# A change to a kernel

A Trainium2 kernel in Tile for eight cores. Each change is traced through the code before it is run; then its result is given, and at the end why.

## The reference

~~~python
import numpy as np
import jax
import jax.numpy as jnp
def _softmax(x, axis=-1):
    return jax.nn.softmax(x, axis=axis)
def _gelu(x):
    return jax.nn.gelu(x, approximate=True)
def _silu(x):
    return jax.nn.silu(x)
def _sigmoid(x):
    return jax.nn.sigmoid(x)
def _layernorm(x, axis=-1, eps=1e-05):
    m = jnp.mean(x, axis=axis, keepdims=True)
    v = jnp.var(x, axis=axis, keepdims=True)
    return (x - m) / jnp.sqrt(v + eps)
def _scatter_add(tgt, idx, src, axis=0):
    return tgt.at[idx].add(src)
def _segment_sum(src, seg, n):
    return jax.ops.segment_sum(src, seg, n)
kernel_name = 'mk_xattn_seq_d1_seqx_r4_17b4b7'
def setup_float32(seed: int=0):
    np.random.seed(seed)
    _w = jnp.asarray
    def _rec_inputs():
        import jax
        import jax.numpy as jnp
        _rk = jax.random.key(0)
        x = -0.000719 + 1.001 * jax.random.normal(jax.random.fold_in(_rk, 1), (8, 512, 320), jnp.float32)
        _lenS = 512 - jax.random.randint(jax.random.fold_in(_rk, 7), (8,), 0, max(1, 512 // 4) + 1, jnp.int32)
        _lenS2 = 512 - jax.random.randint(jax.random.fold_in(_rk, 8), (8,), 0, max(1, 512 // 4) + 1, jnp.int32)
        _ctx_2048P = jax.random.normal(jax.random.fold_in(_rk, 11), (8, 16, 512), jnp.float32)
        _ctx_2048c = jax.random.dirichlet(jax.random.fold_in(_rk, 511), 0.3 * jnp.ones((16,), jnp.float32), (8, 512))
        _ctx_2048t = jnp.einsum('bsk,bkd->bsd', _ctx_2048c, _ctx_2048P)
        _ctx_2048t = _ctx_2048t * jax.lax.rsqrt(jnp.mean(jnp.square(_ctx_2048t)) + 1e-12) * 0.953939
        ctx_2048 = 0.00257118 + 0.99863 * (_ctx_2048t + 0.3 * jax.random.normal(jax.random.fold_in(_rk, 611), (8, 512, 512), jnp.float32))
        fside_S_0 = jax.random.uniform(jax.random.fold_in(_rk, 12), (512,), jnp.float32, 0.0, 0.999706)
        return (x, ctx_2048, fside_S_0)
    x, ctx_2048, fside_S_0 = _rec_inputs()
    def _L0_xattn_setup():
        import jax, jax.numpy as jnp
        import numpy as np
        HEADS = 20
        NUM_TOKENS = 4
        IP_SCALE = 1.0
        SEM_SCALE = 0.5
        RESCALE = 1.0
        EPS = 1e-12
        def _l2norm(x, axis=-1):
            n = jnp.sqrt(jnp.sum(x * x, axis=axis, keepdims=True))
            return x / jnp.maximum(n, EPS)
        key = jax.random.key(0)
        ks = jax.random.split(key, 10)
        B, S, C = (2, 256, 320)
        T, E = (81, 512)
        inp = {'hidden_states': jax.random.normal(ks[0], (B, S, C), jnp.float32), 'encoder_hidden_states': jax.random.normal(ks[1], (B, T, E), jnp.float32), 'spatial_mask': jax.random.uniform(ks[2], (S,), jnp.float32), 'W_q': jax.random.normal(ks[3], (C, C), jnp.float32) * C ** (-0.5), 'W_k': jax.random.normal(ks[4], (E, C), jnp.float32) * E ** (-0.5), 'W_v': jax.random.normal(ks[5], (E, C), jnp.float32) * E ** (-0.5), 'W_k_ip': jax.random.normal(ks[6], (E, C), jnp.float32) * E ** (-0.5), 'W_v_ip': jax.random.normal(ks[7], (E, C), jnp.float32) * E ** (-0.5), 'W_out': jax.random.normal(ks[8], (C, C), jnp.float32) * C ** (-0.5), 'b_out': jnp.zeros((C,), jnp.float32)}
        return inp
    _L0_xattn_all = _L0_xattn_setup()
    _L0_xattn_in = {k: v for k, v in _L0_xattn_all.items() if k in ('W_q', 'W_k', 'W_v', 'W_k_ip', 'W_v_ip', 'W_out', 'b_out')}
    del _L0_xattn_all
    return {'x': x, 'ctx_2048': ctx_2048, 'fside_S_0': fside_S_0, 'L0_xattn_W_q': _L0_xattn_in['W_q'], 'L0_xattn_W_k': _L0_xattn_in['W_k'], 'L0_xattn_W_v': _L0_xattn_in['W_v'], 'L0_xattn_W_k_ip': _L0_xattn_in['W_k_ip'], 'L0_xattn_W_v_ip': _L0_xattn_in['W_v_ip'], 'L0_xattn_W_out': _L0_xattn_in['W_out'], 'L0_xattn_b_out': _L0_xattn_in['b_out']}
def reference_float32(x, ctx_2048, fside_S_0, L0_xattn_W_q, L0_xattn_W_k, L0_xattn_W_v, L0_xattn_W_k_ip, L0_xattn_W_v_ip, L0_xattn_W_out, L0_xattn_b_out):
    import jax
    import jax.numpy as jnp
    def _L0_xattn_ref(hidden_states, encoder_hidden_states, spatial_mask, W_q, W_k, W_v, W_k_ip, W_v_ip, W_out, b_out):
        import jax, jax.numpy as jnp
        import numpy as np
        HEADS = 20
        NUM_TOKENS = 4
        IP_SCALE = 1.0
        SEM_SCALE = 0.5
        RESCALE = 1.0
        EPS = 1e-12
        def _l2norm(x, axis=-1):
            n = jnp.sqrt(jnp.sum(x * x, axis=axis, keepdims=True))
            return x / jnp.maximum(n, EPS)
        B, S, C = hidden_states.shape
        H = HEADS
        Dh = C // H
        attn_scale = Dh ** (-0.5)
        residual = hidden_states
        text_ehs = encoder_hidden_states[:, :-NUM_TOKENS]
        ip_ehs = encoder_hidden_states[:, -NUM_TOKENS:]
        def heads(x):
            return x.reshape(B, -1, H, Dh).transpose(0, 2, 1, 3)
        q = heads(hidden_states @ W_q)
        k_t = heads(text_ehs @ W_k)
        v_t = heads(text_ehs @ W_v)
        scores_t = jnp.einsum('bhsd,bhtd->bhst', q, k_t) * attn_scale
        probs_t = jax.nn.softmax(scores_t, axis=-1)
        text_out = jnp.einsum('bhst,bhtd->bhsd', probs_t, v_t)
        text_out = text_out.transpose(0, 2, 1, 3).reshape(B, S, C)
        k_ip = heads(ip_ehs @ W_k_ip)
        v_ip = heads(ip_ehs @ W_v_ip)
        attn_scores = jnp.einsum('bhsd,bhnd->bhsn', q, k_ip) * attn_scale
        qsem = jnp.einsum('bhst,bte->bhse', probs_t, text_ehs)
        qsem = _l2norm(qsem)
        ip_n = _l2norm(ip_ehs)
        sem = jnp.einsum('bhse,bne->bhsn', qsem, ip_n)
        sem = jax.lax.stop_gradient(sem)
        fused = attn_scores + SEM_SCALE * sem
        probs_ip = jax.nn.softmax(fused, axis=-1)
        probs_ip = probs_ip * spatial_mask[None, None, :, None]
        ip_out = jnp.einsum('bhsn,bhnd->bhsd', probs_ip, v_ip)
        ip_out = ip_out.transpose(0, 2, 1, 3).reshape(B, S, C)
        out = text_out + IP_SCALE * ip_out
        out = out @ W_out + b_out
        out = out + residual
        return out / RESCALE
    x = _L0_xattn_ref(x, ctx_2048, fside_S_0, L0_xattn_W_q, L0_xattn_W_k, L0_xattn_W_v, L0_xattn_W_k_ip, L0_xattn_W_v_ip, L0_xattn_W_out, L0_xattn_b_out)
    return x
_drawn_inputs = setup_float32
def setup_float32(seed=0):
    import zlib
    import numpy as np
    out = dict(_drawn_inputs(seed))
    spreads = {'L0_xattn_b_out': (0.0, 0.1)}
    factors = {}
    for name, (base, spread) in spreads.items():
        noise = np.random.default_rng([zlib.crc32(name.encode()), seed]).standard_normal(out[name].shape)
        drawn = base * np.exp(spread * noise) if base else spread * noise
        out[name] = jnp.asarray(drawn.astype(out[name].dtype))
    for name, factor in factors.items():
        out[name] = (out[name] * factor).astype(out[name].dtype)
    return out
def setup_inputs():
    return {k: jnp.asarray(v).astype(jnp.bfloat16) for k, v in setup_float32(0).items()}
def reference(**inputs):
    out = reference_float32(**{k: v.astype(jnp.float32) for k, v in inputs.items()})
    return jax.tree.map(lambda v: v.astype(jnp.bfloat16), out)
~~~

## The kernel

This version passes the check below.

~~~python
import numpy as np
import ml_dtypes
import concourse.bass as bass
from concourse import mybir
from concourse.masks import make_identity
from contextlib import ExitStack
from concourse.libnrt import PhysicalAddress, get_dma_mask_from_physical, logical_to_physical_core_id
F32 = mybir.dt.float32
BF = mybir.dt.bfloat16
I32 = mybir.dt.int32
ACT = mybir.ActivationFunctionType
ALU = mybir.AluOpType
AX = mybir.AxisListType
ENG = mybir.EngineType
HEADS = [0, 2, 4, 6, 1, 3, 5, 7, 8, 10, 12, 14, 9, 11, 13, 15, 16, 18, 17, 19]
BLK = [0, 0, 1, 1, 2]
SLOT = [h if h < 8 else (h + 4 if h < 16 else h - 8) for h in range(20)]
QORD = [0, 1, 4, 2, 3]
WCH = [0, 2, 1]
TK = [128, 128, 128, 124]
NU = 20
GUARD_STEP = 5
GROUPS = {1: (0,), 2: (1,), 3: (2,), 5: (3, 4), 7: (5, 6), 10: (7, 8, 9), 12: (10, 11), 15: (12, 13, 14), 18: (15, 16, 17)}
BOUND2 = 120.0 ** 2
FULLSUM = (7, 8, 10, 12, 13, 15, 16)
RCAP = 1e12 / 2.0 ** 10
def input_shard_spec():
    return {
        "x": (("core_a", "core_b", "hbm"), None, None),
        "ctx_2048": (("core_a", "core_b", "hbm"), None, None),
    }
def _const():
    ind = np.zeros((128, 32), np.float32)
    mq = np.zeros((128, 5, 20), np.float32)
    mv = np.zeros((128, 3, 32), np.float32)
    par = np.zeros((128, 5), np.float32)
    one = np.zeros((128, 5), np.float32)
    for p in range(128):
        ind[p, p // 32] = 1.0
        for blk in range(3):
            c = blk * 128 + (p if blk < 2 else p % 64)
            if blk < 2 or p < 64:
                sl = SLOT[c // 16]
                mv[p, blk, 16 + sl if sl < 12 else sl - 12] = 1
        g, odd = p // 32, (p // 16) % 2
        for quad in range(5):
            want = quad % 2 if quad < 4 else (0 if g < 2 else 1)
            par[p, quad] = 1.0 if odd == want else 0.0
            if odd == want:
                mq[p, quad, SLOT[HEADS[quad * 4 + g]]] = 1
            one[p, quad] = 1.0 if (odd != want and p % 16 == 0) else 0.0
    f = np.concatenate([mq.reshape(128, 100), mv.reshape(128, 96), par, one], 1)
    return ind.astype(ml_dtypes.bfloat16), f.astype(np.float32)
def kernel(tc, ins, outs):
    nc = tc.nc
    with ExitStack() as st:
        _body(tc, nc, ins, outs[0], st)
def _body(tc, nc, ins, out, st):
    x, ctx, fs = ins["x"], ins["ctx_2048"], ins["fside_S_0"]
    Wq, Wk, Wv = ins["L0_xattn_W_q"], ins["L0_xattn_W_k"], ins["L0_xattn_W_v"]
    Wki, Wvi = ins["L0_xattn_W_k_ip"], ins["L0_xattn_W_v_ip"]
    Wo, bo = ins["L0_xattn_W_out"], ins["L0_xattn_b_out"]
    b_np, f_np = _const()
    b_d = nc.inline_tensor(b_np, name="c_ident")
    f_d = nc.inline_tensor(f_np, name="c_masks")
    PS = bass.MemoryType.PSUM
    pe, dve, act, pool = nc.tensor, nc.vector, nc.scalar, nc.gpsimd
    cst = st.enter_context(tc.tile_pool(name="cst", bufs=1))
    wk = st.enter_context(tc.tile_pool(name="wk", bufs=3))
    fw = st.enter_context(tc.tile_pool(name="fw", bufs=2))
    def ct(shape, dt, name):
        return cst.tile(shape, dt, name=name)
    ctx_sb = ct([128, 4, 512], BF, "ctx_sb")
    x_sb = ct([128, 4, 384], BF, "x_sb")
    wq_sb = ct([128, 3, 384], BF, "wq_sb")
    wk_sb = ct([128, 4, 384], BF, "wk_sb")
    wvg_sb = ct([128, 4, 324], BF, "wvg_sb")
    wki_sb = ct([128, 4, 384], BF, "wki_sb")
    wvi_sb = ct([128, 4, 384], BF, "wvi_sb")
    wf_sb = ct([128, 4, 320], BF, "wf_sb")
    fs_sb = ct([128, 4], BF, "fs_sb")
    ind = ct([128, 32], BF, "ind")
    ident = ct([128, 128], BF, "ident")[:]
    fm = ct([128, 206], F32, "fm")
    ctxT = ct([128, 4, 512], BF, "ctxT")
    xT = ct([128, 3, 512], BF, "xT")
    qM = ct([128, 4, 5, 128], BF, "qM")
    kM = ct([128, 5, 512], BF, "kM")
    sq = ct([128, 2, 5, 512], BF, "sq")
    R = ct([128, 20, 128], BF, "R")
    W = ct([128, 5, 128], BF, "W")
    M = ct([128, 4, 512], BF, "M")
    VG = ct([128, 4, 20, 32], BF, "VG")
    E21 = ct([128, 32], BF, "E21")
    ones = ct([128, 128], BF, "ones")
    warm = ct([128, 512], BF, "warm")
    kbd = ct([128, 5, 20, 4], BF, "kbd")
    vbd = ct([128, 3, 32, 4], BF, "vbd")
    ipkv = ct([128, 2, 3, 4], F32, "ipkv")
    ipsq = ct([128, 4, 4], BF, "ipsq")
    ipr = ct([128, 4], F32, "ipr")
    fs32 = ct([128, 4], F32, "fs32")
    gm = ct([128, 8], F32, "gm")
    gm4 = ct([128, 1], BF, "gm4")
    okb = ct([128, 2], BF, "okb")
    cnt = ct([1, 4], F32, "cnt")
    flag = ct([1, 1], I32, "flag")
    zp = ct([128, 4, 512], BF, "zprev")
    Fs = [ct([128, 512], BF, "F%d" % i) for i in range(2)]
    def r4(w):
        return w.rearrange("(k p) c -> p k c", p=128)
    sy, sc_ = nc.sync, nc.scalar
    act.preload_act_table_set("natural_log_exp_and_others")
    for tb in range(4):
        sy.dma_start(ctx_sb[:, tb, :], ctx[0, tb * 128:(tb + 1) * 128, :])
    make_identity(nc, ident)
    pool.dma_start(fm[:], f_d[:, :])
    pool.dma_start(ind[:], b_d[:, :])
    sy.dma_start(x_sb[:, :, 0:320], r4(x[0]))
    sy.dma_start(wk_sb[:, :, 0:320], r4(Wk[:, :]))
    sy.dma_start(wq_sb[:, 0:2, 0:320], r4(Wq[0:256, :]))
    sy.dma_start(wq_sb[0:64, 2, 0:320], Wq[256:320, :])
    sy.dma_start(wvg_sb[:, :, 0:320], r4(Wv[:, :]))
    dve.memset(warm[:], 0.0)
    pool.memset(x_sb[:, :, 320:384], 0.0)
    pool.memset(wq_sb[64:128, 2, 0:320], 0.0)
    pool.memset(ones[:], 1.0)
    pool.memset(E21[:], 0.0)
    pool.memset(E21[:, 21:22], 1.0)
    pool.memset(VG[:, :, :, 21:32], 0.0)
    pool.memset(VG[:, :, :, 16:17], 1.0)
    pool.memset(wf_sb[:, 1, :], 0.0)
    pool.memset(wf_sb[:, 3, :], 0.0)
    pool.memset(W[:], 0.0)
    Wr = W[:].rearrange("p q (g r) -> p q g r", g=4)
    for quad in range(5):
        for want, gs in (((quad % 2, slice(0, 4)),) if quad < 4 else ((0, slice(0, 2)), (1, slice(2, 4)))):
            r = 16 * (1 - want)
            pool.memset(Wr[:, quad, gs, r:r + 1], -1.0)
    pool.memset(zp[:], 0.0)
    pool.memset(gm[:], 0.0)
    pool.memset(gm4[:], 0.0)
    evb = [ct([128, 8, 320], BF, "ev%d" % i) for i in range(2)]
    for F in Fs:
        pool.memset(F[:, 240:256], 0.0)
        pool.memset(F[:, 240:241], 1.0)
        pool.memset(F[:, 416:512], 0.0)
    sy.dma_start(wki_sb[:, :, 0:320], r4(Wki[:, :]))
    sy.dma_start(wvi_sb[:, :, 0:320], r4(Wvi[:, :]))
    sy.dma_start(wf_sb[:, 0, :], Wo[0:128, :])
    sy.dma_start(wf_sb[:, 2, :], Wo[128:256, :])
    sy.dma_start(wf_sb[0:64, 1, :], Wo[256:320, :])
    sy.dma_start(wf_sb[112:113, 1, :], bo[:].rearrange("(o c) -> o c", o=1))
    sy.dma_start(fs_sb[:], fs[:].rearrange("(k p) -> p k", p=128))
    for w in (wk_sb, wq_sb, wki_sb, wvi_sb):
        pool.tensor_copy(w[:, :, 320:384], w[:, :, 256:320])
    yp = st.enter_context(tc.tile_pool(name="yp", bufs=3, space=PS))
    op = st.enter_context(tc.tile_pool(name="op", bufs=1, space=PS))
    evs = [0]
    def evac(o, i):
        evs[0] += 1
        (dve.tensor_copy if evs[0] % 2 else act.copy)(o, i)
    def k_mm(blk, t):
        for kc in range(4):
            pe.matmul(t[:], wk_sb[:, kc, blk * 128:(blk + 1) * 128], ctxT[:, kc, :], start=kc == 0, stop=kc == 3)
    def q_mm(blk, t):
        for kc in range(3):
            pe.matmul(t[:], wq_sb[:, kc, blk * 128:(blk + 1) * 128], xT[:, kc, :], start=kc == 0, stop=kc == 2)
    def k_of(blk, t, engs, mm=True):
        if mm:
            k_mm(blk, t)
        for q, e in zip([q for q in range(5) if BLK[q] == blk], engs):
            p, o = fm[:, 196 + q:197 + q], fm[:, 201 + q:202 + q]
            if e is dve:
                dve.tensor_scalar(kM[:, q, :], t[:], p, o, ALU.mult, ALU.add)
            else:
                act.activation(kM[:, q, :], t[:], ACT.Identity, bias=o, scale=p)
            pool.tensor_tensor(sq[:, 0, q, :], kM[:, q, :], kM[:, q, :], ALU.mult)
    def q_of(blk, t, engs):
        q_mm(blk, t)
        tv = t[:].rearrange("p (b s) -> p b s", b=4)
        for q, e in zip([q for q in range(5) if BLK[q] == blk], engs):
            p = fm[:, 196 + q:197 + q]
            if e is dve:
                dve.tensor_scalar(qM[:, :, q, :], tv, p, None, ALU.mult)
            else:
                act.mul(qM[:, :, q, :], tv, p)
            sv = sq[:, 1, q, :].rearrange("p (b s) -> p b s", b=4)
            pool.tensor_tensor(sv, qM[:, :, q, :], qM[:, :, q, :], ALU.mult)
    def ytile(shape, dt=F32):
        return yp.tile(shape, dt, name="y", tag="y")
    def gram(j):
        n = 128 * (j + 1)
        t = ytile([128, 512])
        for ec in range(4):
            pe.matmul(t[:, :n], ctxT[:, ec, j * 128:(j + 1) * 128], ctxT[:, ec, 0:n], start=ec == 0, stop=ec == 3)
        def diag():
            (act.copy if j == 1 else dve.tensor_copy)(M[:, j, n - 128:n], t[:, n - 128:n])
        def off():
            if j:
                act.mul(M[:, j, 0:n - 128], t[:, 0:n - 128], 2.0)
        return diag, off
    def ipnorm_a():
        dve.tensor_tensor(ipsq[:], ctxT[:, :, 508:512], ctxT[:, :, 508:512], ALU.mult)
        dve.tensor_copy(wvg_sb[:, :, 320:324], ctxT[:, :, 508:512])
    def ipnorm_b():
        t = ytile([128, 4])
        for ec in range(4):
            pe.matmul(t[:], ones[:], ipsq[:, ec, :], start=ec == 0, stop=ec == 3)
        dve.tensor_scalar(ipr[:], t[:], 1e-24, float(2.0 ** 20), ALU.max, ALU.mult)
    def ipnorm_c():
        act.activation(ipr[:], ipr[:], ACT.Ln)
        act.activation(ipr[:], ipr[:], ACT.Exp, scale=-0.5)
    def ipnorm_d():
        dve.tensor_scalar(ipr[:], ipr[:], float(2.0 ** 21), None, ALU.mult)
    def vg(tb):
        t = ytile([128, 324]) if tb else op.tile([128, 324], F32, name="O", tag="O")
        for ec in range(4):
            pe.matmul(t[:], ctxT[:, ec, tb * 128:(tb + 1) * 128], wvg_sb[:, ec, :], start=ec == 0, stop=ec == 3)
        act.copy(VG[:, tb, 0:16, 0:16].rearrange("p (b a g) d -> p b a g d", b=2, a=2),
                 t[:, 0:256].rearrange("p (b g a d) -> p b a g d", b=2, g=4, a=2))
        act.copy(VG[:, tb, 16:20, 0:16].rearrange("p (a g) d -> p a g d", a=2),
                 t[:, 256:320].rearrange("p (g a d) -> p a g d", g=2, a=2))
        dve.tensor_tensor(VG[:, tb, :, 17:21], t[:, 320:324].unsqueeze(1).broadcast_to([128, 20, 4]),
                          ipr[:].unsqueeze(1).broadcast_to([128, 20, 4]), ALU.mult)
    def ipw_a():
        dve.tensor_copy(fs32[:], fs_sb[:])
        t = ytile([128, 2, 3, 4])
        for z, w in enumerate((wki_sb, wvi_sb)):
            for blk in range(3):
                for ec in range(4):
                    pe.matmul(t[:, z, blk, :], w[:, ec, blk * 128:blk * 128 + 128], ctxT[:, ec, 508:512],
                              start=ec == 0, stop=ec == 3)
        act.copy(ipkv[:], t[:])
        for z, blk in enumerate(BLK):
            pool.tensor_tensor(kbd[:, z, :, :], fm[:, z * 20:z * 20 + 20].unsqueeze(2).broadcast_to([128, 20, 4]),
                               ipkv[:, 0, blk, :].unsqueeze(1).broadcast_to([128, 20, 4]), ALU.mult)
        for blk in range(3):
            off = 100 + blk * 32
            pool.tensor_tensor(vbd[:, blk, :, :], fm[:, off:off + 32].unsqueeze(2).broadcast_to([128, 32, 4]),
                               ipkv[:, 1, blk, :].unsqueeze(1).broadcast_to([128, 32, 4]), ALU.mult)
    def ipw_b():
        t = ytile([128, 320])
        for kc in range(3):
            pe.matmul(t[:], vbd[:, kc, :, :].rearrange("p u n -> p (u n)"), wf_sb[:, WCH[kc], :], start=kc == 0, stop=kc == 2)
        act.copy(wf_sb[0:32, 3, :], t[0:32, :])
        act.copy(wf_sb[64:112, 1, :], t[64:112, :])
    P, Z = {}, {}
    def stiles():
        return [sp.tile([128, 2, 512], F32, name="S%d" % i, tag="S%d" % i) for i in range(2)]
    def scores_at(kq_, qq_, pt):
        S = stiles()
        for tb in range(4):
            for g in range(4):
                pe.matmul(S[g // 2][:, g % 2, tb * 128:(tb + 1) * 128], kq_(32 * g, tb), qq_(32 * g),
                          start=True, stop=True, tile_position=(32 * g, 0))
        for hf in range(2):
            act.activation(pt[:, 2 * hf:2 * hf + 2, :, :].rearrange("p g t s -> p g (t s)"), S[hf][:], ACT.Exp, scale=0.25)
    def sq_of(u):
        return u // 5, QORD[u % 5]
    def scores(u):
        sb, quad = sq_of(u)
        if u not in P:
            P[u] = wk.tile([128, 4, 4, 128], BF, name="P", tag="P", bufs=6)
        scores_at(lambda r, tb: kM[r:r + 32, quad, tb * 128:(tb + 1) * 128], lambda r: qM[r:r + 32, sb, quad, :], P[u])
    def Y_at(p, z, i, cs=((0, 4),), via_act=False, dst=None):
        m = TK[i]
        for c, e in cs:
            w = e - c
            y = dst if dst is not None else ytile([128, w, 128])
            for j in range(i, 4):
                k = TK[j]
                pe.matmul(y[:m, :, :], M[:k, j, i * 128:i * 128 + m], p[:k, c:e, j, :], start=j == i, stop=j == 3)
            zv = z[:m, i, :].rearrange("p (g s) -> p g s", g=4)[:, c:e, :]
            if via_act:
                ysb = fw.tile([128, w, 128], BF, name="ysb", tag="ysb")
                act.copy(ysb[:m, :, :], y[:m, :, :])
                pool.tensor_tensor(zv, ysb[:m, :, :], p[:m, c:e, i, :], ALU.mult)
            else:
                dve.tensor_tensor(zv, y[:m, :, :], p[:m, c:e, i, :], ALU.mult)
    def zadd(z, a, b, e):
        m = TK[b]
        e.tensor_tensor(z[:m, a, :], z[:m, a, :], z[:m, b, :], ALU.add)
    def Y(u, i, *args, **kw):
        if u not in Z:
            Z[u] = wk.tile([128, 4, 512], BF, name="Z", tag="Z", bufs=5)
        Y_at(P[u], Z[u], i, *args, **kw)
    def outp_mm(o, p, z, v, zs):
        for j in range(4):
            k = TK[j]
            for g in range(4):
                pe.matmul(o[32 * g:32 * g + 32, :], v(k, j, g), p[:k, g, j, :],
                          start=j == 0, stop=False, tile_position=(0, 32 * g))
        for j in zs:
            for g in range(4):
                pe.matmul(o[32 * g:32 * g + 32, :], E21[:TK[j], :], z[:TK[j], j, g * 128:(g + 1) * 128],
                          start=False, stop=j == zs[-1], tile_position=(0, 32 * g))
    def outp_at(p, z, v, r, zs):
        o = op.tile([128, 128], F32, name="O", tag="O")
        outp_mm(o, p, z, v, zs)
        act.copy(r, o[:])
    def rix(sb, quad):
        if sb == 0:
            return QORD.index(quad)
        return sb * 5 + (quad if sb < 3 else QORD.index(quad))
    def outp(us):
        n = len(us)
        o = op.tile([128, n, 128], F32, name="O", tag="O")
        lo = min(rix(*sq_of(u)) for u in us)
        for u in us:
            sb, quad = sq_of(u)
            outp_mm(o[:, rix(sb, quad) - lo, :], P[u], Z[u], lambda k, j, g: VG[:k, j, quad * 4 + g, :], (0, 2, 3) if u in (1, 2) else (0,) if u in FULLSUM else (0, 2))
        act.copy(R[:, lo:lo + n, :], o[:])
    fin = {}
    U4 = "p (u n) -> p u n"
    def bc(a, n):
        return a.unsqueeze(2).broadcast_to([128, a.shape[1], n])
    def fin0(sb):
        d = fin[sb] = {}
        n = d["n"] = 20 if sb < 3 else 12
        t = ytile([128, 20, 32], BF) if sb < 3 else op.tile([128, 20, 32], BF, name="O", tag="O")
        for quad in QORD if sb < 3 else QORD[0:3]:
            b, a = divmod(quad, 2)
            if quad < 4:
                dst = t[:, b * 12:b * 12 + 8, :].rearrange("p (g a) r -> p a g r", a=2)[:, a]
            else:
                dst = t[:, 8:12, :].rearrange("p (g a) r -> p a g r", a=2)
            pe.transpose(dst, R[:, rix(sb, quad), :], ident)
        T = d["T"] = fw.tile([128, 20, 32], BF, name="Tt", tag="Tt")
        act.copy(T[:, 0:n, :], t[:, 0:n, :])
        d["sc"] = fw.tile([128, 8, 20], F32, name="sc", tag="sc")
        d["big"] = fw.tile([128, 4, 20, 4], F32, name="big", tag="big")
    def fin0b(sb, i=None):
        d = fin[sb]
        i = ytile([128, 80])[:] if i is None else i
        for quad in range(5):
            pe.matmul(i, qM[:, sb, quad, :], kbd[:, quad, :, :].rearrange("p u n -> p (u n)"),
                      start=quad == 0, stop=quad == 4)
        ips = d["ips"] = fw.tile([128, 80], F32, name="ips", tag="ips")
        act.copy(ips[:], i)
    def sl(sb):
        d = fin[sb]
        n = d["n"]
        return d, n, [d["sc"][:, i, 0:n] for i in range(8)], [d["big"][:, i, 0:n, :] for i in range(4)]
    def fin1(sb):
        d, n, (rden, n2, r, w, mx, sm, rs, rd2), _ = sl(sb)
        T, F = d["T"], Fs[sb % 2]
        dve.reciprocal(rden, T[:, 0:n, 16])
        dve.scalar_tensor_tensor(rd2, rden, float(2.0 ** 20), rden, ALU.mult, ALU.mult)
        dve.scalar_tensor_tensor(n2, T[:, 0:n, 21], 1e-30, rd2, ALU.max, ALU.mult)
        pool.tensor_tensor(F[:, 0:192].rearrange(U4, u=12), T[:, 0:12, 0:16], bc(rden[:, 0:12], 16), ALU.mult)
        if n > 12:
            pool.tensor_tensor(F[:, 256:384].rearrange(U4, u=8), T[:, 12:20, 0:16], bc(rden[:, 12:20], 16), ALU.mult)
    def fin1b(sb):
        d, n, (rden, n2, r, w, mx, sm, rs, rd2), _ = sl(sb)
        act.activation(r, n2, ACT.Ln)
        act.activation(r, r, ACT.Exp, scale=-0.5)
    def fin2(sb):
        fin2x(sb, dve)
        fin2y(sb)
    def fin2x(sb, e):
        d, n, (rden, n2, r, w, mx, sm, rs, rd2), (sem, f1, ee, _) = sl(sb)
        if e is dve:
            dve.scalar_tensor_tensor(w, r, RCAP, rden, ALU.min, ALU.mult)
        else:
            e.tensor_scalar(w, r, RCAP, None, ALU.min)
            e.tensor_tensor(w, w, rden, ALU.mult)
        e.tensor_tensor(sem, d["T"][:, 0:n, 17:21], bc(w, 4), ALU.mult)
        e.tensor_scalar(sem, sem, 2.0, -2.0, ALU.min, ALU.max)
        e.tensor_tensor(f1, sem, d["ips"][:, 0:4 * n].rearrange(U4, u=n), ALU.add)
    def fin2y(sb):
        d, n, (rden, n2, r, w, mx, sm, rs, rd2), (sem, f1, ee, _) = sl(sb)
        dve.tensor_reduce(mx, f1, AX.X, ALU.max)
        dve.tensor_tensor(f1, f1, bc(mx, 4), ALU.subtract)
    def fin2b(sb):
        d, n, (rden, n2, r, w, mx, sm, rs, rd2), (sem, f1, ee, _) = sl(sb)
        act.activation(ee, f1, ACT.Exp, scale=0.25)
    def fin3(sb):
        fin3x(sb)
        fin3y(sb)
    def fin3x(sb):
        fin3s(sb)
        fin3r(sb)
    def fin3s(sb):
        d, n, (rden, n2, r, w, mx, sm, rs, rd2), (sem, f1, ee, pr) = sl(sb)
        dve.tensor_reduce(sm, ee, AX.X, ALU.add)
    def fin3r(sb):
        d, n, (rden, n2, r, w, mx, sm, rs, rd2), _ = sl(sb)
        dve.reciprocal(rs, sm)
    def fin3y(sb, e=None):
        d, n, (rden, n2, r, w, mx, sm, rs, rd2), (sem, f1, ee, pr) = sl(sb)
        F = Fs[sb % 2]
        parts = [(F[:, 192:240], 0, 12), (F[:, 384:416], 12, 20)][:1 if n == 12 else 2]
        if e is pool:
            pool.tensor_scalar(rs, rs, fs32[:, sb:sb + 1], None, ALU.mult)
        for f, a, b in parts:
            f = f.rearrange(U4, u=b - a)
            if e is pool:
                pool.tensor_tensor(f, ee[:, a:b, :], bc(rs[:, a:b], 4), ALU.mult)
            else:
                dve.scalar_tensor_tensor(f, ee[:, a:b, :], fs32[:, sb:sb + 1], bc(rs[:, a:b], 4), ALU.mult, ALU.mult)
    def fin4(sb, chunks=(0, 1, 2, 3)):
        F = Fs[sb % 2]
        t = ytile([128, 4, 128], BF)
        for i, c in enumerate(chunks):
            pe.transpose(t[:, i, :], F[:, c * 128:(c + 1) * 128], ident)
        FT = fw.tile([128, 4, 128], BF, name="FT", tag="FT")
        act.copy(FT[:, 0:len(chunks), :], t[:, 0:len(chunks), :])
        return FT
    def outmm(o, FT, chunks, start, stop):
        for i, c in enumerate(chunks):
            pe.matmul(o, FT[:, i, :], wf_sb[:, c, :], start=start and i == 0, stop=stop and i == len(chunks) - 1)
    def addx(o, sb):
        for kc in range(3):
            w = 128 if kc < 2 else 64
            pe.matmul(o[:, kc * 128:kc * 128 + w], xT[:, kc, sb * 128:(sb + 1) * 128], ident[:, 0:w], start=False, stop=False)
    def fin5(sb):
        o = ytile([128, 320])[:]
        mine = fw.tile([128, 320], BF, name="mine", tag="mine")
        outmm(o, fin[sb]["FT"], range(4), True, True)
        dve.tensor_tensor(mine[:], o, x_sb[:, sb, 0:320], ALU.add)
        send(sb, mine)
    def fin5a(sb):
        o = fin[sb]["o"] = ytile([128, 320])[:]
        outmm(o, fin[sb]["FT"], (0, 1, 2), True, False)
        addx(o, sb)
        pe.matmul(o, fin[sb]["FT"][:, 3, :], wf_sb[:, 3, :], start=False, stop=True)
    def fin5b(cc, sb, o):
        mine = fw.tile([128, 320], BF, name="mine", tag="mine")
        act.copy(mine[:], o)
        send_to_root(cc, sb, mine)
    def send(sb, mine):
        ev = evb[sb]
        with tc.collective(replica_groups=[list(range(8))], shared_outs=[ev[:]], sems=1) as cc:
            (recv,) = cc.sems
            inc = cc.remote_dma_broadcast_einops(ev[:], mine[:], remote_sem=recv, repeat="R p f -> S p R f")
            cc.wait_inc(recv, inc, acquire=[ev[:]])
        nc.sync.dma_start(out[:, sb * 128:(sb + 1) * 128, :].rearrange("r p c -> p r c"), ev[:])
    def send_to_root(cc, sb, mine):
        ev = evb[sb - 2]
        for arm in tc.SwitchCoreId([ENG.Pool]):
            gather(cc, cc.sems[sb - 2], arm, ev, mine)
        rows = out[:, sb * 128:(sb + 1) * 128, :].rearrange("r p c -> p r c")
        nc.sync.dma_start(rows[:, 0, :], mine[:])
        nc.sync.dma_start(rows[:, 1:8, :], ev[:, 1:8, :])
    def gather(cc, recv, arm, ev, mine):
        rank, node = arm.logical % 8, arm.node_id_4
        first = arm.logical - rank
        phys = [logical_to_physical_core_id(first + r, node) for r in range(8)]
        to = PhysicalAddress.from_phys(phys[0], node_id=node)
        masks = [get_dma_mask_from_physical(c, phys[0]) for c in phys]
        if rank:
            cc.remote_dma(ev[:, rank, :], mine[:], remote_sem=recv, pid=to.pnc, routing_id=to.rid, dma_engine_mask=masks[rank])
        else:
            cc.wait_entry_barrier(synchronizes=[ev[:]])
            cc.wait_inc(recv, sum(m.bit_count() for m in masks[1:]), acquire=[ev[:]])
    def keep_warm(n):
        t = ytile([128, 512])
        for _ in range(n):
            pe.matmul(t[:], warm[:, 0:128], warm[:], start=True, stop=True)
    def last():
        a, b = NU - 2, NU - 1
        F = Fs[1]
        def tv(u):
            return t4.rearrange("p (g a) r -> p a g r", a=2)[:, 0 if u == a else 1]
        def pv(u):
            for g in range(4):
                for j in range(4):
                    k = TK[j]
                    pe.matmul(tv(u)[:, g, 0:21], P[u][:k, g, j, :], VG[:k, j, sq_of(u)[1] * 4 + g, 0:21],
                              start=u == a and g == 0 and j == 0, stop=u == b and g == 3 and j == 3)
        def zr(u, j):
            k = TK[j]
            for g in range(4):
                h = 2 * g + (0 if u == a else 1)
                pe.matmul(tz[:, h:h + 1], Z[u][:k, j, g * 128:(g + 1) * 128], ones[:k, 0:1],
                          start=u == a and j == 0 and g == 0, stop=u == b and j == 0 and g == 3)
        scores(b)
        fin2(2)
        Y(a, 0)
        outp(GROUPS[a])
        fin2b(2)
        b0, b1 = stiles()
        t4 = b0[:, 0, 0:256].rearrange("p (h r) -> p h r", h=8)
        o = b1[:, 0, 0:320]
        Y(a, 1)
        fin3x(2)
        fin0(3)
        tz = op.tile([128, 8], F32, name="O", tag="O")
        Y(a, 2)
        fin3y(2, pool)
        Y(a, 3, via_act=True)
        fin0b(3, b0[:, 1, 0:80])
        fin1(3)
        fin1b(3)
        Y(b, 3, dst=b1[:, 1, :].rearrange("p (g s) -> p g s", g=4))
        Y(b, 2)
        fin2x(3, pool)
        with tc.collective(replica_groups=[list(range(8))], shared_outs=[e[:] for e in evb], sems=2,
                           alternate_barrier_sems=True) as cc:
            rest(a, b, F, b1, t4, o, tz, pv, zr, cc)
    def rest(a, b, F, b1, t4, o, tz, pv, zr, cc):
        pv(a)
        Y(b, 1)
        for j in range(4):
            zr(a, j)
        Y(b, 0, ((0, 2),), dst=b1[:, 1, 0:256].rearrange("p (g s) -> p g s", g=2))
        pv(b)
        l = fw.tile([128, 8, 8], F32, name="l", tag="l")
        lb = fw.tile([128, 4, 8, 4], F32, name="lb", tag="lb")
        rden, rd2, n2, r, mx, sm, rs = [l[:, i, :] for i in range(7)]
        g2, sem, f1, ee = [lb[:, i] for i in range(4)]
        dve.reciprocal(rden, t4[:, :, 16])
        Y(b, 0, ((2, 4),))
        dve.scalar_tensor_tensor(rd2, rden, float(2.0 ** 20), rden, ALU.mult, ALU.mult)
        dve.tensor_tensor(g2, t4[:, :, 17:21], bc(rden, 4), ALU.mult)
        fin[2]["FT"] = fin4(2)
        zr(b, 3)
        zr(b, 2)
        zr(b, 1)
        zr(b, 0)
        dve.scalar_tensor_tensor(n2, tz[:], 1e-30, rd2, ALU.max, ALU.mult)
        act.activation(r, n2, ACT.Ln)
        act.activation(r, r, ACT.Exp, scale=-0.5)
        fin2y(3)
        fin2b(3)
        fin5a(2)
        dve.tensor_tensor(F[:, 256:384].rearrange(U4, u=8), t4[:, :, 0:16], bc(rden, 16), ALU.mult)
        dve.scalar_tensor_tensor(sem, bc(r, 4), RCAP, g2, ALU.min, ALU.mult)
        fin3s(3)
        dve.tensor_scalar(sem, sem, 2.0, -2.0, ALU.min, ALU.max)
        fin3r(3)
        dve.tensor_tensor(f1, sem, fin[3]["ips"][:, 48:80].rearrange(U4, u=8), ALU.add)
        dve.tensor_reduce(mx, f1, AX.X, ALU.max)
        dve.tensor_tensor(f1, f1, bc(mx, 4), ALU.subtract)
        fin3y(3)
        FT = fin4(3, (2, 0))
        fin5b(cc, 2, fin[2]["o"])
        keep_warm(1)
        outmm(o, FT, (2, 0), True, False)
        act.activation(ee, f1, ACT.Exp, scale=0.25)
        addx(o, 3)
        FT = fin4(3, (1,))
        keep_warm(1)
        outmm(o, FT, (1,), False, False)
        dve.tensor_reduce(sm, ee, AX.X, ALU.add)
        dve.reciprocal(rs, sm)
        dve.scalar_tensor_tensor(F[:, 384:416].rearrange(U4, u=8), ee, fs32[:, 3:4], bc(rs, 4), ALU.mult, ALU.mult)
        FT = fin4(3, (3,))
        outmm(o, FT, (3,), False, True)
        fin5b(cc, 3, o)
    def guard_norms(z):
        t = ytile([128, 512])
        for g in range(4):
            pe.matmul(t[32 * g:32 * g + 32, :], ind[:], sq[:, z, g, :], start=True, stop=True, tile_position=(0, 32 * g))
        dve.tensor_reduce(gm[:, z:z + 1], t[:], AX.X, ALU.max)
    def guard_norms4():
        t = ytile([128, 512])
        for z in range(2):
            pe.matmul(t[32 * z:32 * z + 32, :], ind[:], sq[:, z, 4, :], start=True, stop=True, tile_position=(0, 32 * z))
        dve.tensor_reduce(gm4[0:64, 0:1], t[0:64, :], AX.X, ALU.max)
    def guard_ok():
        t = op.tile([128, 2], F32, name="O", tag="O")
        for z in range(2):
            pe.matmul(t[0:32, z:z + 1], ident[:, 32 * z:32 * z + 32], gm4[:], start=True, stop=True, tile_position=(0, 0))
        dve.tensor_copy(gm[0:32, 2:4], t[0:32, :])
        for z in range(2):
            dve.tensor_tensor(gm[:, 4 + z:5 + z], gm[:, 2 * z:2 * z + 1], gm[:, 2 * z + 1:2 * z + 2], ALU.mult)
        dve.tensor_scalar(okb[:], gm[:, 4:6], BOUND2, None, ALU.is_le)
    def guard_flag():
        t = op.tile([32, 2], F32, name="O", tag="O")
        pe.matmul(t[:], ones[:, 0:32], okb[:], start=True, stop=True, tile_position=(0, 0))
        dve.tensor_reduce(cnt[:, 0:1], t[0:1, :], AX.X, ALU.add)
        dve.tensor_scalar(flag[:], cnt[:, 0:1], 255.5, None, ALU.is_lt)
    def fallback():
        mx = ct([128, 4], F32, "mx")
        pt = ct([128, 4, 4, 128], BF, "ptmp")
        zt = ct([128, 4, 512], BF, "ztmp")
        k1 = ct([128, 512], BF, "k1")
        q1 = ct([128, 128], BF, "q1")
        w1 = ct([128, 128], BF, "w1")
        v1 = ct([128, 4, 4, 32], BF, "v1")
        r1 = ct([128, 128], BF, "r1")
        g = GUARD_STEP
        fl = "p o s -> p (o s)"
        with tc.For_i(0, 5, 1) as qd:
            dve.tensor_copy(k1[:], kM[:, bass.ds(qd, 1), :].rearrange(fl))
            with tc.For_i(0, 4, 1) as sb:
                cur = qM[:, bass.ds(sb, 1), bass.ds(qd, 1), :].rearrange("p b o s -> p (b o s)")
                dve.tensor_copy(q1[:], cur)
                S = stiles()
                for r in range(4):
                    pe.matmul(S[r // 2][:, r % 2, 0:508], q1[32 * r:32 * r + 32, :], k1[32 * r:32 * r + 32, 0:508],
                              start=True, stop=True, tile_position=(32 * r, 0))
                for r in range(2):
                    dve.tensor_reduce(mx[:, 2 * r:2 * r + 2], S[r][:, :, 0:508], AX.X, ALU.max)
                dve.tensor_tensor(w1[:].rearrange("p (g r) -> p g r", g=4),
                                  W[:, bass.ds(qd, 1), :].rearrange("p o (g r) -> p (o g) r", g=4),
                                  mx[:].unsqueeze(2).broadcast_to([128, 4, 32]), ALU.mult)
                t = ytile([128, 128], BF)
                pe.transpose(t[:], w1[:], ident)
                dve.tensor_tensor(cur, q1[:], t[:], ALU.add)
        with tc.For_i(0, g + 2, 1) as u:
            qd = u % 5
            dve.tensor_copy(k1[:], kM[:, bass.ds(qd, 1), :].rearrange(fl))
            dve.tensor_copy(q1[:], qM[:].rearrange("p b q s -> p (b q) s")[:, bass.ds(u, 1), :].rearrange(fl))
            dve.tensor_copy(v1[:], VG[:, :, bass.ds(qd * 4, 4), :])
            scores_at(lambda r, tb: k1[r:r + 32, tb * 128:(tb + 1) * 128], lambda r: q1[r:r + 32, :], pt)
            for i in range(4):
                Y_at(pt, zt, i)
            zadd(zt, 0, 1, dve)
            zadd(zt, 2, 3, dve)
            outp_at(pt, zt, lambda k, j, g: v1[:k, j, g, :], r1[:], (0, 2))
            dve.tensor_copy(R[:, bass.ds(u, 1), :].rearrange(fl), r1[:])
            dve.tensor_copy(P[g][:], P[g + 1][:])
            dve.tensor_copy(P[g + 1][:], pt[:])
            for i in range(4):
                m = TK[i]
                dve.tensor_copy(Z[g][:m, i, :], zp[:m, i, :])
                dve.tensor_copy(zp[:m, i, :], zt[:m, i, :])
    steps = {u: [[], [], [], [], []] for u in range(NU - 2)}
    steps[1][0] = [lambda: k_of(1, ytile([128, 512]), (dve, act))]
    steps[1][1] = [lambda: q_of(1, ytile([128, 512]), (act, dve))]
    steps[4][1] = [guard_ok]
    steps[2][1] = [ipw_a]
    steps[6][2] = [ipw_b]
    steps[5][4] = [guard_flag]
    for sb in range(3):
        b = 5 * sb + 6
        for ph, sl_, f in ((0, 1, fin0), (1, 1, fin0b), (1, 4, fin1), (1, 0, fin1b),
                           (2, 4, fin2), (2, 0, fin2b),
                           (5, 4, fin3),
                           (5, 3, lambda sb: fin[sb].__setitem__("FT", fin4(sb))), (6, 1, fin5)):
            if b + ph < NU - 2:
                steps[b + ph][sl_].append(lambda sb=sb, f=f: f(sb))
    fv = []
    def man():
        return tc.manual_schedule(engines={ENG.PE, ENG.Activation, ENG.DVE})
    def step(u):
        scores(u + 1)
        for f in steps[u][4]:
            f()
        for i in range(4):
            Y(u, i)
            if i == 1:
                zadd(Z[u], 0, 1, pool)
            if i == 3 and u not in (1, 2):
                zadd(Z[u], 2, 3, pool)
                if u in FULLSUM:
                    zadd(Z[u], 0, 2, pool)
            for f in steps[u][i]:
                f()
        if u in (2, 3):
            guard_norms(u - 2)
        if u == GUARD_STEP:
            fv.append(nc.values_load(flag[0:1, 0:1], engines=[ENG.PE, ENG.Activation, ENG.DVE, ENG.Pool, ENG.SP]))
        if u in GROUPS:
            outp(GROUPS[u])
        if u == 3:
            guard_norms4()
    with man():
        with tc.tile_pool(name="pp", bufs=4, space=PS) as pp:
            def ptile(shape, dt):
                return pp.tile(shape, dt, name="pt", tag="pt")
            t = ptile([128, 512], F32)
            for _ in range(4):
                pe.matmul(t[:], warm[:, 0:128], warm[:], start=True, stop=True)
            for tb in range(4):
                t = ptile([128, 4, 128], BF)
                for ec in range(4):
                    pe.transpose(t[:, ec, :], ctx_sb[:, tb, ec * 128:(ec + 1) * 128], ident)
                evac(ctxT[:, :, tb * 128:(tb + 1) * 128], t[:])
            d0, _ = gram(0)
            d0()
            ipnorm_a()
            d1, o1 = gram(1)
            d1()
            o1()
            d2, o2 = gram(2)
            xt = []
            for sb in range(4):
                t = ptile([128, 3, 128], BF)
                for kc in range(3):
                    pe.transpose(t[:, kc, :], x_sb[:, sb, kc * 128:(kc + 1) * 128], ident)
                evac(xT[:, :, sb * 128:(sb + 1) * 128], t[:])
            d2()
            o2()
            ipnorm_b()
            k_of(0, ytile([128, 512]), (dve, dve))
            q_of(0, op.tile([128, 512], F32, name="O", tag="O"), (act, act))
            d3, o3 = gram(3)
        sp = st.enter_context(tc.tile_pool(name="sp", bufs=1, space=PS, reuse_waits="tile"))
        scores(0)
        d3()
        ipnorm_c()
        o3()
        k_of(2, ytile([128, 512]), (dve,))
        q_of(2, ytile([128, 512]), (dve,))
        ipnorm_d()
        vg(0)
        vg(1)
        scores(1)
        Y(0, 0)
        vg(2)
        Y(0, 1)
        zadd(Z[0], 0, 1, pool)
        vg(3)
        Y(0, 2)
        Y(0, 3)
        zadd(Z[0], 2, 3, pool)
        for u in range(1, GUARD_STEP):
            step(u)
        step(GUARD_STEP)
    with tc.If(fv[0] != 0, preferred_fallthrough_block=True):
        fallback()
    with man():
        for u in range(GUARD_STEP + 1, NU - 2):
            step(u)
        last()
~~~

## The check

Each version is built for the chip and then run in the instruction-level simulator with its race detector on. The run must end, and the outputs must be finite and agree with the reference within bounds. A version can fail by a data race, a semaphore race, a deadlock, NaN or inf, wrong values, a read of memory that it has not written, or a refusal by the build. The simulator fills memory that was never written with NaN and refuses most reads of bytes that still belong to an earlier tile. Tile gives a tile its slot at its first write; tiles of one tag take their slots in the order in which the code first writes them, while other ready work may be reordered; a deadlock over slots is found when the kernel is built.

## Change 1, to the kernel above

~~~diff
--- before.py
+++ after.py
@@ -300,8 +300,6 @@
         outp_mm(o, p, z, v, zs)
         act.copy(r, o[:])
     def rix(sb, quad):
-        if sb == 0:
-            return QORD.index(quad)
         return sb * 5 + (quad if sb < 3 else QORD.index(quad))
     def outp(us):
         n = len(us)
@@ -571,7 +569,7 @@
         t = op.tile([32, 2], F32, name="O", tag="O")
         pe.matmul(t[:], ones[:, 0:32], okb[:], start=True, stop=True, tile_position=(0, 0))
         dve.tensor_reduce(cnt[:, 0:1], t[0:1, :], AX.X, ALU.add)
-        dve.tensor_scalar(flag[:], cnt[:, 0:1], 255.5, None, ALU.is_lt)
+        dve.tensor_scalar(flag[:], cnt[:, 0:1], 255.5, None, ALU.is_ge)
     def fallback():
         mx = ct([128, 4], F32, "mx")
         pt = ct([128, 4, 4, 128], BF, "ptmp")
~~~

### Trace

1. Hunks.
- `rix`: for `sb == 0` the index was `QORD.index(quad)` and is now `quad`. It touches slots 0 to 4 of `R`, through `outp` and `fin0`.
- `guard_flag`: `is_lt` becomes `is_ge` on `cnt` against 255.5. It touches `flag`, `fv[0]` and therefore which side of `tc.If(fv[0] != 0, ...)` runs.
- No tile, tag, bank or shape changes.

2. Slots of sb 0 in `outp`. QORD is [0,1,4,2,3], so units 0..4 are quads 0,1,4,2,3.
- Old slots are 0,1,2,3,4; new slots are 0,1,4,2,3.
- Groups (0,), (1,), (2,) write slots 0, 1, 4.
- Group (3,4) has `lo` = 2 and n = 2, with offsets 0 and 1, and writes R[2:4]. It is contiguous.
- All five slots are written once. `fin0(0)` reads `R[:, rix(sb, quad), :]` with the same function, so the ordinary path keeps its meaning.
- For sb 1, group (7,8,9) gives 9,7,8 with lo 7, as before. The last group of sb 3 is untouched.

3. What does the flag become?
- `okb` is 1 where the norm product is at most 14400. Heads have 16 channels with q and k entries near unit scale, so squared norms of some tens at most give products of a few thousand.
- All 256 entries should then be 1, so `cnt` = 256. Old: 256 < 255.5 gives 0. New: 256 >= 255.5 gives 1.
- `fallback()` therefore runs on every core with these inputs. Its correctness now decides the result.

4. First fallback loop, qd 0..4 and sb 0..3.
- `S[r // 2][:, r % 2, 0:508]`: the four row tiles go to four separate 2 KiB banks, so the row-tile collision the Trainium skill describes for one bank does not arise. The reduction reads only 0:508, all written.
- `w1` is W (−1 at row `16 * (1 - want)` of each group) times `mx`. Transposed, it puts −max into that row of `cur`.
- That row held zero in qM (parity mask `par`), and kM holds 1 there (`one`, odd != want and p % 16 == 0). Scores become s − max.
- Rounding max to bf16 shifts all keys of a query alike, and both denominator and squared norm carry the same factor. The softmax is unchanged.
- Does the added row disturb `fin0b`? `kbd` comes from `mq`, which is 1 only where odd == want, so the row meets zero.

5. Second loop, u 0..6 (`g + 2` = 7).
- `q1` is qM flattened as (b q), so u = 2 is sb 0, quad 2, with `qd = u % 5` = 2 and `v1` from VG positions 8..11. The result goes to R[2].
- Under the old `rix`, `fin0(0)` would have read R[2] as quad 4; the new one reads it as quad 2. Slots 3 and 4 likewise now hold quads 3 and 4. The first hunk is what makes this branch agree with its reader.
- u = 5 and 6 are sb 1, quads 0 and 1, matching `sq_of(5)` and `sq_of(6)`.

6. State handed on.
- At u = 6, P[5] takes the old P[6] (unit 5's `pt`) and P[6] takes unit 6's. Z[5] takes `zp`, unit 5's `zt`; then `zp` takes unit 6's.
- Z[5] carries sums 0+1 and 2+3. `outp((5,6))` reads it with (0, 2), since 5 is not in FULLSUM. Step 6 recomputes Z[6] from P[6].
- `fin0(0)` is at step 6, after the If, so nothing consumed old R or qM for a final value before it.

7. Unwritten reads in the branch?
- `zp` is memset before the first copy. `zt` is written `[:m]` with TK rows, and block 3 is read only to 124 rows by `zadd` and the copies.
- `pt` is written whole by both `activation` calls. `M` is read only at i <= j, the part `gram` fills.
- `k1`, `q1`, `v1` and `mx` are written each trip before use.

8. Operand rules and ordering.
- DVE operations there have at most one PSUM input: `y` with `p`, `q1` with `t`. Their SBUF operands start at partition 0.
- In `outp_mm` the four column tiles use separate quadrants, so their `start` flags do not clear each other. E21 sums run j = 0, then 2, stopping at 2.
- Tile generates the semaphores, including at loop back edges. The fallback instructions were already emitted and built, so no new build check appears.

9. Later units use the adjusted qM.
- P is about at most 1, denominators are at least about 1, and n2 stays far above 1e-30. No overflow or zero reciprocal follows.
- `fallback()` holds no collective and the collectives come after the `If`, so no peer is missing whichever branch a core takes.

10. Weighing: the riskiest new access is `fin0(0)` reading R after the fallback has written it by natural unit order. It closes on `return sb * 5 + (quad if sb < 3 ...)`, which matches `R[:, bass.ds(u, 1), :]`. The inverted flag sends the run through a slower branch that computes the same softmax. What remains is that a branch with dynamic indices is now executed. A pass is forecast.

Verdict before the run: it passes the check (chance of passing: 84 in 100).

### Result

The version passed the check.

## Why change 1 passed

A near version gave wrong values:

~~~text
AssertionError: relative error 2.327968e-01 > 2e-2
assert 0.23279682942519672 < 0.02
~~~

From that version to this one:

~~~diff
--- before.py
+++ after.py
@@ -301,6 +301,4 @@
         act.copy(r, o[:])
     def rix(sb, quad):
-        if sb == 0:
-            return QORD.index(quad)
         return sb * 5 + (quad if sb < 3 else QORD.index(quad))
     def outp(us):
~~~

The easiest place to break was the hand-over of sb 0 in `R`. With `ALU.is_ge`, a count of 256 gives flag 1 and `fallback()` runs. Its second loop writes `R[:, bass.ds(u, 1), :]` with `qd = u % 5`, so slots 0 to 4 hold quads 0, 1, 2, 3, 4. `fin0(0)`, called at step 6 after the `If`, reads `R[:, rix(sb, quad), :]`. The new `rix` returns `quad` for sb 0, so reader and writer agree.

The near version differs only in keeping `return QORD.index(quad)` for sb 0. There `fin0` takes quad 4 from slot 2, quad 2 from slot 3 and quad 3 from slot 4, while the fallback had put quads 2, 3 and 4 in them. Heads of three quads are mixed up in the first 128 rows, which is finite and wrong: relative error 2.327968e-01 against 2e-2. If no core took the fallback, `outp` and `fin0` would share either `rix` and both versions would agree, so the message shows the branch ran.

The rule comes from the code: writer and reader must use one index map. The kernel before change 1 also has the old `rix`; `ALU.is_lt` protected it there by skipping the fallback. Its fallback with large norms is not run, but by these lines would mix the same quads. A chip would follow the same indices.

The trace in hindsight. The forecast was right. Step 5 decided it: it matched the fallback's natural order against the reader and named the mismatch under the old `rix`, which the near version's run bears out. Step 2 recounts correctly: units 0 to 4 are quads 0, 1, 4, 2, 3, and group (3,4) fills slots 2 and 3. One clause of step 4 is false: the denominator carries the rounding factor once, but the squared norm is quadratic in `P` and carries its square, which the product with `rd2` cancels, so the conclusion that the softmax is unchanged holds. 

Step 3 rested on a guess at the norms, "some tens at most". The near version's failure settles that the fallback ran on at least one core; it does not show that every core ran it. The pass settles, in the simulator, the hand-over of `P` and `Z` in step 6 and the adjusted `qM` in steps 4 and 9.

To carry over. When a change makes a rarely taken branch run, compare the slot order in which that branch writes a shared buffer with the index function its later reader uses, since a permutation shared by the ordinary writer and reader may be missing from the branch.
